# A change to a kernel

A Trainium2 kernel in raw Bass. Each change is traced through the code before it is run; then its result is given, and at the end why.

## The inputs

From the reference program:

~~~python
kernel_name = 'mk_flamingo_gated_d4_seqx_r8_5f686c'
~~~

The reference program's inputs, by name, type and shape:

~~~text
x: float32 [8, 128, 512]
ctx_4096: float32 [8, 128, 512]
mask_BxSxS2_bk0: bool [8, 128, 128]
g_xattn: float32 [4]
g_ffn: float32 [4]
L0_xattn_position_bias: float32 [32, 128, 128]
L0_xattn_ln_weight: float32 [512]
L0_xattn_w_q: float32 [4096, 512]
L0_xattn_w_k: float32 [4096, 512]
L0_xattn_w_v: float32 [4096, 512]
L0_xattn_w_out: float32 [512, 4096]
L0_ffn_W_base: float32 [512, 512]
L0_ffn_b_base: float32 [512]
L0_ffn_W_router: float32 [8, 512]
L0_ffn_A_stack: float32 [8, 16, 512]
L0_ffn_B_stack: float32 [8, 512, 16]
L1_xattn_Wq: float32 [1536, 512]
L1_xattn_Wk: float32 [384, 512]
L1_xattn_Wv: float32 [384, 512]
L1_xattn_Wo: float32 [512, 1536]
L1_ffn_W_base: float32 [512, 512]
L1_ffn_b_base: float32 [512]
L1_ffn_W_gate: float32 [8, 512]
L1_ffn_A: float32 [8, 16, 512]
L1_ffn_B: float32 [8, 512, 16]
L2_xattn_Wq: float32 [512, 512]
L2_xattn_bq: float32 [512]
L2_xattn_Wk: float32 [512, 512]
L2_xattn_bk: float32 [512]
L2_ffn_weight_q: int32 [512, 512]
L2_ffn_scale: float32 [512, 8]
L2_ffn_zp: float32 [512, 8]
L2_ffn_bias: float32 [512]
L3_xattn_Wq: float32 [512, 512]
L3_xattn_bq: float32 [512]
L3_xattn_Wk: float32 [512, 128]
L3_xattn_bk: float32 [128]
L3_xattn_Wv: float32 [512, 128]
L3_xattn_bv: float32 [128]
L3_xattn_Wo: float32 [512, 512]
L3_xattn_bo: float32 [512]
L3_ffn_w_gate: float32 [256, 512]
L3_ffn_s_wgate: float32 [256]
L3_ffn_w_up: float32 [256, 512]
L3_ffn_s_wup: float32 [256]
L3_ffn_w_down: float32 [512, 256]
L3_ffn_s_wdown: float32 [512]
L3_ffn_inv_gate: float32 [512]
L3_ffn_inv_up: float32 [512]
L3_ffn_inv_inter: float32 [256]
~~~

## The kernel

This version passes the check below. Parts that the changes do not touch are left out, as marked.

~~~python
from contextlib import ExitStack
import concourse.bass as bass
from concourse import mybir
F32 = mybir.dt.float32
F32R = mybir.dt.float32r
BF16 = mybir.dt.bfloat16
U8 = mybir.dt.uint8
U32 = mybir.dt.uint32
I32 = mybir.dt.int32
ALU = mybir.AluOpType
ACT = mybir.ActivationFunctionType
AX_X = mybir.AxisListType.X
P = 128
NB = 8
# ... lines 15 to 22 left out
NHP = H0 // 2
# ... lines 24 to 40 left out
UNITS = 12
PASSES = ((0, 0), (0, 1), (1, 0))
def build(nc, A, out):
    with ExitStack() as ctx:
        sems = {}
        def S(name):
            if name not in sems:
                sems[name] = ctx.enter_context(nc.semaphore(name))
            return sems[name]
# ... lines 50 to 264 left out
        def _(sp):
# ... lines 266 to 269 left out
            def load_bias(n, par):
                if not (isinstance(n, int) and n < 2):
                    sp.wait_ge(S("s_added"), 4 * (n - 1))
                sp.dma_start(pbias[:, par], A["pbias"][n].rearrange("h q k -> q h k")).then_inc(S(f"pb{par}_ld"), 16)
# ... lines 274 to 289 left out
            def step(n, par):
# ... lines 291 to 294 left out
                load_bias(n + 1, 1 - par)
            with sp.Fori(0, (NHP - 2) // 2) as it:
                step(2 * it + 1, 1)
                step(2 * it + 2, 0)
            load_w("v", NHP - 1)
            load_w("o", NHP - 1)
            sp.wait_ge(S("pj"), UNITS * (NHP - 1) + 4)
# ... lines 302 to 312 left out
            sp.wait_ge(S("pj"), UNITS * NHP)
# ... lines 314 to 368 left out
        def _(pool):
# ... lines 370 to 391 left out
            with pool.Fori(0, NHP - 2) as p:
                weights(p)
            split("v", NHP - 1)
            split("o", NHP - 2)
            split("o", NHP - 1)
# ... lines 397 to 471 left out
                    if u in (0, 2):
                        add_bias(L3X, i, tb["x3"], (u // 2,))
                    if u == 1 and not last:
                        rsqrt(NPAIR * (L3X - 1) + i + 1)
                    if u == 3 and not first:
                        f3_rsqrt(i - 1)
                    if u >= G3 and not first:
                        f3_smooth(i - 1, (u - G3) // 2, u % 2)
                    if u >= G3 and last:
                        c = u - G3
                        pool.wait_ge(S("wf_hi"), c + 2)
                        e = pool.tensor_tensor(wg3p[1][:, c, :], wg3[:, c, :], wg3p[0][:, c, :].bitcast(F32), ALU.subtract)
                        if c == DC - 1:
                            e.then_inc(S("wf_lo"), 1)
            x3_pool(0, True, False)
            with pool.Fori(1, NPAIR - 1) as i:
                x3_pool(i, False, False)
            x3_pool(NPAIR - 1, False, True)
            f3_rsqrt(NPAIR - 1)
            for j in range(2):
                for w in range(2):
                    f3_smooth(NPAIR - 1, j, w)
            def f3_add(i):
                for j in range(2):
                    pool.wait_ge(S("f3_yd"), 2 * i + j + 2)
                    pool.tensor_tensor(x_res[:, 2 * i + j, :], x_res[:, 2 * i + j, :], yd[:, j, :], ALU.add).then_inc(S("res"), 1)
            pairs(pool, f3_add)
        @block.scalar
        def _(act):
            def context_chunk(c):
                act.wait_ge(S(f"c{c}_loaded"), 16)
                act.activation(cT[0][:, c, :], c_raw[:, c, :], ACT.Copy).then_inc(S("c_hi"), 1)
            def round_w(m, n, used, count):
                act.wait_ge(S(f"w{m}_ld"), 16 * (n + 1))
                if used:
                    act.wait_ge(S(used), count)
                act.activation(w_part[m][0][:], w_stage[m][:], ACT.Copy).then_inc(S(f"w{m}_hi"), 1)
            def store_unit(p, par, u, order):
                act.wait_ge(S("pj"), UNITS * p + order + 1)
                src = bank(order if isinstance(p, int) and p == 0 and order < 4 else order % 2)
                if u < 8:
                    t = qT if u < 4 else kT
                    h, half = (u % 4) // 2, u % 2
                    act.activation(t[:, par, h, half * 512:(half + 1) * 512], src, ACT.Copy).then_inc(S("pj_out"), 1)
                else:
                    v = u - 8
                    act.activation(vA[:, par, 2 * v:2 * v + 2, :], src.rearrange("p (b n) -> p b n", b=2),
                                   ACT.Copy).then_inc(S("pj_out"), 1)
            round_w("k", 0, None, 0)
            for c in range(DC):
                context_chunk(c)
            round_w("v", 0, None, 0)
            act.wait_ge(S("c_lo"), DC)
            for u in range(4, 8):
                store_unit(0, 0, u, u - 4)
            round_w("q", 0, None, 0)
            for u in range(8, 12):
                for b in (2 * (u - 8), 2 * (u - 8) + 1):
                    act.wait_ge(S("xw_ready"), b + 1)
                    act.activation(xT[0][:, :, b * P:(b + 1) * P], xw[b % 4], ACT.Copy).then_inc(S("x_hi"), 1)
                store_unit(0, 0, u, u - 4)
            act.wait_ge(S("g_loaded"), 48)
            act.activation(gates[:], gates[:], ACT.Tanh).then_inc(S("gates_ready"), 1)
            round_w("k", 1, "pj", 4)
            act.wait_ge(S("xr_used"), NB)
            for u in range(3):
                store_unit(0, 0, u, u + 8)
            round_w("q", 1, "pj", 12)
            store_unit(0, 0, 3, 11)
            def exps(p, g):
                act.wait_ge(S("m_ready"), 4 * p + g + 1)
                for t in range(4):
                    e = act.activation(sA[:, g % 2, t, :], sA[:, g % 2, t, :], ACT.Exp, bias=nmA[:, g % 2, t:t + 1],
                                       scale=-1.0, accum_out=smA[:, g % 2, t:t + 1])
                e.then_inc(S("e_done"), 1)
            def store_pT(p, g):
                act.wait_ge(S("tp"), 4 * p + g + 1)
                act.activation(pTA[:, g % 2, :], bank(4), ACT.Copy).then_inc(S("pT_ready"), 1)
            def store_at(p, g):
# ... lines 551 to 566 stand in the diff
                store_at(p, 0)
                unit(3)
                store_pT(p, 1)
                unit(4)
# ... lines 571 to 578 stand in the diff
                unit(6)
                exps(p, 3)
                store_at(p, 2)
                unit(7)
                store_pT(p, 3)
                unit(8)
                store_at(p, 3)
                unit(9)
                if last_q:
# ... lines 588 to 598 stand in the diff
                    src, t = bank(j).rearrange("p (c t) -> p c t", c=DC), slice(j * P, (j + 1) * P)
                    if L in WHOLE:
                        act.activation(xnT[:, :, t], src, ACT.Copy).then_inc(S("xnT_ready"), 1)
                    if L in PARTS:
                        act.activation(xnTp[0][:, :, t], src, ACT.Copy).then_inc(S("xnT_hi"), 1)
            def high(part, raw, name):
                act.activation(part[:], raw, ACT.Copy).then_inc(S(name + "_hi"), 1)
            def context_high(n):
                act.wait_ge(S("cT_ld"), 16 * (n + 1))
                high(cTpp[0], cTp[:], "cT")
            def store_next(L, i, last):
                store_xnT(L + 1 if last else L, 0 if last else i + 1)
            def ffn_act(L):
                second = int(L == L1F)
                def body(i, last):
                    for j in range(2):
                        act.wait_ge(S("ffn_top"), NB * second + 2 * i + j + 1)
                        act.activation(e2[:, j, :], m8[:, j, 0:1], ACT.Exp, bias=m8[:, j, 1:2], scale=-1.0)\
                           .then_inc(S("ffn_e2"), 1)
                    for j in range(2):
                        act.wait_ge(S("ffn_hst"), NB * second + 2 * i + j + 1)
                        act.activation(hsT[:, j, :], bank(2 + j)[:, 256:256 + P], ACT.Copy).then_inc(S("ffn_hsT"), 1)
                    store_next(L, i, last)
                return body
            def x1_act(i, last):
                for c in range(NCH):
                    act.wait_ge(S("k1_mm"), NCH * i + c + 1)
                    src = bank(2 + c).rearrange("p (s b t) -> p b s t", s=2, b=2)
                    act.activation(k1[:, c].rearrange("p b (s t) -> p b s t", s=2), src[0:HD1], ACT.Copy)
                    act.activation(k1[c * BLK:(c + 1) * BLK, G1 - 1].rearrange("p b (s t) -> p b s t", s=2), src[HD1:P],
                                   ACT.Copy).then_inc(S("k1_ready"), 1)
                def queries(kv, c0, c1):
                    act.wait_ge(S("q1_mm"), 8 * i + 2 * kv + c0 // 2 + 1)
                    src = bank(6 + c0 // 2).rearrange("p (c t) -> p c t", c=2)
                    act.activation(q1[:, kv % 2, c0:c1, :], src[0:HD1, 0:c1 - c0], ACT.Copy, scale=float(HD1) ** -0.5)
                    for c in range(c0, c1):
                        e = act.activation(q1[c * BLK:(c + 1) * BLK, kv % 2, G1 - 1, :], src[HD1:P, c - c0], ACT.Copy,
                                           scale=float(HD1) ** -0.5)
                    e.then_inc(S("q1_ready"), 1)
                def probs(kv, b):
                    act.wait_ge(S("x1_max"), 8 * i + 2 * kv + b + 1)
                    s = banks2[1 + b][:].rearrange("p a (h k) -> p (a h) k", h=2)
                    for h in range(G1):
                        e = act.activation(p1[:, b, h, :], s[:, h, :], ACT.Exp, bias=nm[:, b, h:h + 1],
                                           accum_out=sm[:, b, h:h + 1])
                        if h % 2:
                            e.then_inc(S("x1_e"), 1)
                def probsT(kv, b):
                    for t in range(2):
                        act.wait_ge(S("x1_tp"), 2 * (8 * i + 2 * kv + b) + t + 1)
                        act.activation(pT1[:, t, :], bank(t), ACT.Copy).then_inc(S("x1_pT_hi"), 1)
                queries(0, 0, 2)
                queries(0, 2, NCH)
                def attended(kv, b):
                    act.wait_ge(S("x1_pv"), 8 * i + 2 * kv + b + 1)
                    src, t = bank(2 + 2 * b).rearrange("p (h t) -> p h t", h=G1), slice(b * P, (b + 1) * P)
                    act.activation(at1[0:HD1, NCH * kv:NCH * kv + NCH, t], src[0:HD1, 0:NCH], ACT.Copy)
                    if b == 1:
                        for c in range(NCH):
                            e = act.activation(at1[HD1:P, NCH * kv + c, t], src[c * BLK:(c + 1) * BLK, G1 - 1], ACT.Copy)
                        e.then_inc(S("x1_at1"), 1)
                for kv in range(KV1):
                    probs(kv, 0)
                    probs(kv, 1)
                    for b in range(2):
                        probsT(kv, b)
                        if kv + 1 < KV1:
                            queries(kv + 1, 2 * b, min(2 * b + 2, NCH))
                        attended(kv, b)
                if not last:
                    context_high(i + 1)
                store_next(L1X, i, last)
            def x2_queries(i):
                for c in range(DC):
                    if c % 2 == 0:
                        act.wait_ge(S("q2_mm"), 2 * i + c // 2 + 1)
                    e = act.activation(q2[:, c, :], bank(2 + c // 2)[:, (c % 2) * PT2:(c % 2 + 1) * PT2], ACT.Identity,
                                       bias=bq2[:, c:c + 1], scale=float(D) ** -0.5)
# ... lines 677 to 775 left out
        def _(pe):
            pe.sem_inc(S("o_done"), 1)
            pe.wait_ge(S("const_ready"), 1)
            def unit(p, par, u, order):
                if not (isinstance(p, int) and p == 0):
                    pe.wait_ge(S("pj_out"), UNITS * p + order - 1)
# ... lines 782 to 786 left out
                    h, half = (u % 4) // 2, u % 2
                    n = 0
                    for c in range(DC):
                        for l, r in PASSES:
                            mm = pe.matmul(dst, w[l][:, c, h * P:(h + 1) * P], t[r][:, c, half * 512:(half + 1) * 512],
                                           start=n == 0, stop=n == 3 * DC - 1)
                            n += 1
                else:
                    for k in range(2):
                        b, n = 2 * (u - 8) + k, 0
                        for c in range(DC):
                            for l, r in PASSES:
                                mm = pe.matmul(dst[:, k * PT2:(k + 1) * PT2], cT[l][:, c, b * P:(b + 1) * P],
                                               wv_["v"][r][:, c, :], start=n == 0, stop=n == 3 * DC - 1)
                                n += 1
                mm.then_inc(S("pj"), 1)
            pe.wait_ge(S("wk_lo"), 1)
            for c in range(DC):
                pe.wait_ge(S("c_lo"), c + 1)
                for u in range(4):
                    h, half = u // 2, u % 2
                    for n, (l, r) in enumerate(PASSES):
                        mm = pe.matmul(bank(u), wv_["k"][l][:, c, h * P:(h + 1) * P],
                                       cT[r][:, c, half * 512:(half + 1) * 512], start=c == 0 and n == 0,
                                       stop=c == DC - 1 and n == len(PASSES) - 1)
                    if c == DC - 1:
                        mm.then_inc(S("pj"), 1)
            for u in range(8, 12):
                for b in (2 * (u - 8), 2 * (u - 8) + 1):
                    pe.wait_ge(S("xr_ready"), b + 1)
                    if b >= 2:
                        pe.wait_ge(S("xw_ready"), b - 1)
                    for c in range(DC):
                        mm = pe.transpose(bank(4 + b % 2)[:, c * P:(c + 1) * P], xr[:, b, c * P:(c + 1) * P], ident[:])
                    mm.then_inc(S("xr_used"), 1)
                if u == 8:
                    pe.wait_ge(S("wv_lo"), 1)
                unit(0, 0, u, u - 4)
            pe.wait_ge(S("wq_lo"), 1)
            for u in range(4):
                pe.wait_ge(S("x_split"), NB // 2 * (u % 2 + 1))
                unit(0, 0, u, u + 8)
            def head_pair(p, par, hold=False, last=False):
                def proj_unit(u):
                    if u % 4 == 0:
                        pe.wait_ge(S(f"w{'qkv'[u // 4]}_lo"), p + 2)
                    unit(p + 1, 1 - par, u, u)
                def scores(g):
                    if g == 2:
                        pe.wait_ge(S("pj_out"), UNITS * (p + 1))
                    for t in range(4):
                        b = 4 * (g % 2) + t
                        mm = pe.matmul(bank(2 + g % 2)[:, t * P:(t + 1) * P], qT[:, par, g // 2, b * P:(b + 1) * P],
                                       kT[:, par, g // 2, b * P:(b + 1) * P], start=True, stop=True)
                    mm.then_inc(S("s_done"), 1)
                def turn(g):
                    pe.wait_ge(S("p_ready"), 4 * p + g + 1)
                    for t in range(4):
                        mm = pe.transpose(bank(4)[:, t * P:(t + 1) * P], sA[:, g % 2, t, :], ident[:])
                    mm.then_inc(S("tp"), 1)
                def attend(g):
                    pe.wait_ge(S("pT_ready"), 4 * p + g + 1)
                    pe.wait_ge(S("at_lo"), 4 * p + g + 1)
                    for t in range(4):
                        b = 4 * (g % 2) + t
                        mm = pe.matmul(bank(5)[:, t * P:(t + 1) * P], vA[:, par, b, (g // 2) * P:(g // 2 + 1) * P],
                                       pTA[:, g % 2, t * P:(t + 1) * P], start=True, stop=True)
                    mm.then_inc(S("pv"), 1)
                def out_products(p, b0, b1):
                    for b in range(b0, b1):
                        if isinstance(p, int) and p == NHP - 1 and b >= 2:
                            pe.wait_ge(S("res"), b - 1)
                        else:
                            pe.wait_ge(S("o_added"), NB * p + b + 1)
                        n = 0
                        for h in range(2):
                            for l, r in PASSES:
                                mm = pe.matmul(bank(6 + b % 2), atT[l][:, h, b * P:(b + 1) * P], wo_[r][:, h, :],
# ... lines 865 to 894 stand in the diff
                proj_unit(0)
                proj_unit(1)
                turn(0)
                proj_unit(2)
                attend(0)
                proj_unit(3)
                scores(2)
                turn(1)
                proj_unit(4)
                attend(1)
                proj_unit(5)
                scores(3)
                turn(2)
                proj_unit(6)
                attend(2)
                proj_unit(7)
                turn(3)
                proj_unit(8)
                attend(3)
# ... lines 914 to 920 stand in the diff
                head_pair(2 * it + 1, 1)
            head_pair(NHP - 2, 0, hold=True)
            head_pair(NHP - 1, 1, last=True)
            def turn_half(L, i, j):
                pe.wait_ge(S("xn_ready"), NB * (L - 1) + 2 * i + j + 1)
                for c in range(DC):
                    mm = pe.transpose(bank(j)[:, c * P:(c + 1) * P], xn[:, j, c * P:(c + 1) * P], ident[:])
                mm.then_inc(S("tr"), 1)
            def turn_xn(L, i):
                for j in range(2):
                    turn_half(L, i, j)
            def turn_next(L, i, last):
                turn_xn(L + 1 if last else L, 0 if last else i + 1)
            def wait_xnT(L, i, j):
                pe.wait_ge(S("xnT_ready"), NB * WHOLE[L] + 2 * i + j + 1)
            def wait_parts(L, i, j):
                pe.wait_ge(S("xnT_lo"), NB * PARTS[L] + 2 * i + j + 1)
            def split_product(dst, w, x, c0=0, c1=DC):
                for c in range(c0, c1):
                    for n, (l, r) in enumerate(PASSES):
                        mm = pe.matmul(dst, w(l, c), x(r, c), start=c == 0 and n == 0,
                                       stop=c == DC - 1 and n == len(PASSES) - 1)
                return mm
            def ffn_pe(L, f):
                w, second = ffn[f], int(L == L1F)
                def body(i, last):
                    for j in range(2):
                        wait_xnT(L, i, j)
                        for c in range(DC):
                            mm = pe.matmul(bank(2 + j)[:, 0:NE + P], xnT[:, c, j * P:(j + 1) * P], w["ra"][:, c, :],
                                           start=c == 0, stop=c == DC - 1)
                        mm.then_inc(S("ffn_ra"), 1)
                    for j in range(2):
                        pe.wait_ge(S("res"), NB * L + 2 * i + j - 1)
                        for c in range(DC):
                            pe.matmul(bank(4 + j), xnT[:, c, j * P:(j + 1) * P], w["base"][:, c, :],
                                      start=c == 0, stop=False)
                    for j in range(2):
                        pe.wait_ge(S("ffn_hs"), NB * second + 2 * i + j + 1)
                        pe.transpose(bank(2 + j)[:, 256:256 + P], hs[:, j, :], ident[:]).then_inc(S("ffn_hst"), 1)
                    turn_next(L, i, last)
                    for j in range(2):
                        pe.wait_ge(S("ffn_hsT"), NB * second + 2 * i + j + 1)
                        pe.matmul(bank(4 + j), hsT[:, j, :], w["up"][:], start=False, stop=True).then_inc(S("ffn_out"), 1)
                pe.wait_ge(S("ffn_ld"), 64 * (second + 1))
                pairs_ahead(pe, body)
            def x1_pe(i, last):
                wait_parts(L1X, i, 1)
                for s, t in ((1, xnTp), (0, cTpp)):
                    if s == 0:
                        pe.wait_ge(S("cT_lo"), i + 1)
                    for n in range(NCH):
                        if s == 1 and n == 2:
                            pe.wait_ge(S("res"), NB * L1X)
                        mm = split_product(bank(2 + n)[:, s * PT2:(s + 1) * PT2], lambda l, c: wk1[l][:, c, n * P:(n + 1) * P],
                                           lambda r, c: t[r][:, c, :])
                        if s == 0:
                            mm.then_inc(S("k1_mm"), 1)
                def queries(kv, k0, k1, c0=0, c1=DC):
                    for k in range(k0, k1):
                        n = (NCH * kv + k) * P
                        mm = split_product(bank(6 + k // 2)[:, (k % 2) * PT2:(k % 2 + 1) * PT2],
                                           lambda l, c: wq1[l][:, c, n:n + P], lambda r, c: xnTp[r][:, c, :], c0, c1)
                        if k > 0 and c1 == DC:
                            mm.then_inc(S("q1_mm"), 1)
                pe.wait_ge(S("res"), NB * L1X + 2 * i)
                pe.wait_ge(S("wq1_lo"), 1)
                queries(0, 0, NCH)
                for s, t in enumerate((cTpp, xnTp)):
                    for b in range(2):
                        if 2 * b + s < NCH:
                            pe.wait_ge(S("k1_lo"), NCH * i + 2 * b + s + 1)
                        mm = split_product(bank(2 + 2 * b + s)[:, 0:KV1 * HD1], lambda l, c: t[l][:, c, b * P:(b + 1) * P],
                                           lambda r, c: wv1[r][:, c, :])
                        mm.then_inc(S("v1_mm"), 1)
                def scores(kv, b):
                    q, k = (q1[:, kv % 2], q1_lo[:, kv % 2]), (k1[:, kv], k1_lo[kv])
                    for h in range(G1):
                        if h % 2 == 0 and b == 0:
                            pe.wait_ge(S("q1_lo"), 8 * i + 2 * kv + h // 2 + 1)
                        for n, (l, r) in enumerate(PASSES):
                            mm = pe.matmul(bank(2 + 2 * b + h // 2)[:, (h % 2) * PT2:(h % 2 + 1) * PT2],
                                           q[l][:, h, b * P:(b + 1) * P], k[r][:, b, :], start=n == 0,
                                           stop=n == len(PASSES) - 1)
                    mm.then_inc(S("x1_s"), 1)
                def turn(kv, b):
                    n = 8 * i + 2 * kv + b
                    pe.wait_ge(S("x1_p"), n + 1)
                    for s in range(2):
                        for h in range(G1):
                            mm = pe.transpose(bank(s)[:, h * P:(h + 1) * P], p1[:, b, h, s * P:(s + 1) * P], ident[:])
                        mm.then_inc(S("x1_tp"), 1)
# ... lines 1013 to 1030 left out
                for kv in range(KV1):
                    for b in range(2):
# ... lines 1033 to 1036 left out
                        scores(kv, b)
# ... lines 1038 to 1044 left out
                    for b in range(2):
                        turn(kv, b)
# ... lines 1047 to 1117 left out
            def x3_pe(i, first, last):
# ... lines 1119 to 1125 left out
                def scores(u):
                    j, g = u // G3, u % G3
                    for half in range(2):
                        pe.matmul(banks2[2 - u % 2][:, half, :], q3[:, g, j * P:(j + 1) * P],
                                  kbd[:, j, 4 * half:4 * half + 4, :], start=True, stop=True).then_inc(S("x3_s"), 1)
                def turn(u):
                    for half in range(2):
                        pe.wait_ge(S(f"x3_p{half}"), U3 * i + u + 1)
                        for h in range(4):
                            mm = pe.transpose(bank(half)[:, h * P:(h + 1) * P], p3[:, u % 3, 4 * half + h, :], ident[:])
                        mm.then_inc(S("x3_tp"), 1)
# ... lines 1137 to 1150 left out
                scores(0)
                pe.wait_ge(S("q3_ready"), 2 * i + 2)
                scores(1)
                if not first:
                    x3_project(i - 1, 1)
                for u in range(U3):
                    turn(u)
                    if u + 2 < U3:
                        scores(u + 2)
# ... lines 1160 to 1232 left out
        def _(dve):
            dve.sem_inc(S("at_lo"), 1)
# ... lines 1235 to 1254 left out
                                     op1=ALU.mult).then_inc(S("a_var"), 1)
            dve.wait_ge(S("a_rstd"), 1)
            for b in range(NB):
                dve.tensor_scalar(xr[:, b, :], x_res[:, b, :], mv[:, b, 0:1], rr[:, b:b + 1], ALU.subtract,
                                  ALU.mult).then_inc(S("xr_ready"), 1)
            dve.wait_ge(S("g_loaded"), 48)
            def x_lo(b):
                dve.wait_ge(S("x_hi"), b + 1)
                dve.tensor_tensor(xT[1][:, :, b * P:(b + 1) * P], xw[b % 4], xT[0][:, :, b * P:(b + 1) * P].bitcast(F32),
                                  ALU.subtract).then_inc(S("x_split"), 1)
            for b in range(NB):
                dve.wait_ge(S("xr_used"), b + 1)
                if b >= 4:
                    dve.wait_ge(S("x_split"), b - 3)
                dve.tensor_tensor(xw[b % 4], bank(4 + b % 2).rearrange("p (c t) -> p c t", c=DC),
                                  ln_w[:].unsqueeze(2).to_broadcast([P, DC, P]), ALU.mult).then_inc(S("xw_ready"), 1)
                if b >= 1:
                    x_lo(b - 1)
            x_lo(NB - 1)
            dve.wait_ge(S("m_loaded"), 16)
            dve.tensor_scalar(madd[:], mask_raw, -1.0, BIG, ALU.add, ALU.mult)
            dve.wait_ge(S("a_rstd"), 2)
            for b in range(NB):
                dve.tensor_scalar(x_res[:, b, :], x_res[:, b, :], mv[:, b, 0:1], rstd[:, b:b + 1], ALU.subtract, ALU.mult)
            dve.drain()
            dve.wait_ge(S("wq_hi"), 2)
            dve.tensor_tensor(w_part["q"][1][:], w_stage["q"][:], w_part["q"][0][:].bitcast(F32),
                              ALU.subtract).then_inc(S("wq_lo"), 1)
            def ln_stats(b0, k=0, done="var_ready", j0=0):
                for j in range(j0, 2):
                    dve.bn_stats(stat[:, k + j, :], x_res[:, b0 + j, :])
                dve.drain()
                for j in range(2):
                    dve.bn_aggr(mv[:, k + j, :], stat[:, k + j, :])
                dve.drain()
                dve.tensor_scalar(ve[:, k:k + 2], mv[:, k:k + 2, 1], EPS, None, ALU.add).then_inc(S(done), 1)
            def ln_apply(n, b0):
                dve.wait_ge(S("rstd_ready"), n + 1)
                if not (isinstance(n, int) and n == 0):
                    dve.wait_ge(S("tr"), 2 * n)
                for j in range(2):
                    dve.tensor_scalar(xn[:, j, :], x_res[:, b0 + j, :], mv[:, j, 0:1], rstd[:, j:j + 1],
                                      ALU.subtract, ALU.mult).then_inc(S("xn_ready"), 1)
            def head_pair(p, par, it, hold=False, last=False):
                def scores(g):
                    s, h, hb = sA[:, g % 2], g // 2, g % 2
                    if g == 0:
                        dve.wait_ge(S(f"pb{par}_ld"), 16 * (it + 1))
                    dve.wait_ge(S("s_done"), 4 * p + g + 1)
                    dve.tensor_tensor(s, bank(2 + g % 2).rearrange("p (t k) -> p t k", t=4),
                                      pbias[:, par, h, :].unsqueeze(1).to_broadcast([P, 4, P]), ALU.add)\
                       .then_inc(S("s_added"), 1)
                    dve.drain()
                    for t in range(4):
                        e = dve.tensor_tensor_reduce(out=s[:, t, :], in0=s[:, t, :], in1=madd[:, 4 * hb + t, :], scale=-1.0,
                                                     scalar=0.1 * BIG, op0=ALU.add, op1=ALU.min,
                                                     accum_out=nmA[:, g % 2, t:t + 1])
                    e.then_inc(S("m_ready"), 1)
                def norm(g):
                    dve.wait_ge(S("e_done"), 4 * p + g + 1)
                    dve.tensor_scalar(rsA[:, g % 2], smA[:, g % 2], SUM_FLOOR, None, ALU.max)
                    dve.drain()
                    dve.reciprocal(rsA[:, g % 2], rsA[:, g % 2])
                    dve.drain()
                    for t in range(4):
                        e = dve.tensor_scalar(sA[:, g % 2, t, :], sA[:, g % 2, t, :], rsA[:, g % 2, t:t + 1], None, ALU.mult)
                    e.then_inc(S("p_ready"), 1)
                def rest(g):
                    dve.wait_ge(S("at_hi"), 4 * p + g + 1)
                    at = slice((g % 2) * 512, (g % 2 + 1) * 512)
                    dve.tensor_tensor(atT[1][:, g // 2, at], bank(5), atT[0][:, g // 2, at].bitcast(F32), ALU.subtract)\
                       .then_inc(S("at_lo"), 1)
                def add_out(p, b):
                    dve.wait_ge(S("o_done"), NB * p + b + 2)
                    dve.tensor_tensor(x_res[:, b, :], bank(6 + b % 2), x_res[:, b, :], ALU.add).then_inc(S("o_added"), 1)
                if last:
                    scores(0)
                    scores(1)
# ... lines 1333 to 1351 stand in the diff
                    norm(0)
                    for g in range(1, 4):
                        scores(g)
                        norm(g)
                        rest(g - 1)
                if last:
                    def begin_sum(b):
                        dve.scalar_tensor_tensor(out=x_res[:, b, :], in0=x_res[:, b, :], scalar=gates[:, 0:1],
                                                 in1=x_raw[:, b, :], op0=ALU.mult, op1=ALU.add)
                    dve.wait_ge(S("x_again"), 32)
                    for b in range(NB // 2):
                        begin_sum(b)
                    rest(3)
                    for b in range(NB // 2, NB):
                        begin_sum(b)
                    dve.drain()
                    for b in range(NB):
                        dve.wait_ge(S("o_done"), NB * p + b + 2)
                        dve.scalar_tensor_tensor(out=x_res[:, b, :], in0=bank(6 + b % 2), scalar=gates[:, 0:1],
                                                 in1=x_res[:, b, :], op0=ALU.mult, op1=ALU.add).then_inc(S("res"), 1)
                        if b == 3:
                            ln_stats(0)
                        if b == 5:
                            ln_apply(0, 0)
                else:
                    rest(3)
                    if not hold:
                        for b in range(NB):
                            add_out(p, b)
            with dve.Fori(0, (NHP - 2) // 2) as it:
                head_pair(2 * it, 0, it)
                head_pair(2 * it + 1, 1, it)
            head_pair(NHP - 2, 0, (NHP - 2) // 2, hold=True)
            dve.wait_ge(S("gates_ready"), 1)
            dve.wait_ge(S("tb_ld"), 48)
            for k, g in (("f0", 4), ("f1", 5), ("f2", 6)):
                e = dve.tensor_scalar(tb[k][:], tb[k][:], gates[:, g:g + 1], None, ALU.mult)
            e.then_inc(S("tb_ready"), 1)
            head_pair(NHP - 1, 1, (NHP - 2) // 2, last=True)
            def next_stats(i):
                ln_stats(2 * i + 2 if not isinstance(i, int) else (2 * i + 2) % NB)
            def next_apply(L, i):
                ln_apply(NPAIR * (L - 1) + i + 1, 2 * i + 2 if not isinstance(i, int) else (2 * i + 2) % NB)
            def part_lo(L, i, j):
                if L in PARTS:
                    dve.wait_ge(S("xnT_hi"), NB * PARTS[L] + 2 * i + j + 1)
                    t = slice(j * P, (j + 1) * P)
                    dve.tensor_tensor(xnTp[1][:, :, t], bank(j).rearrange("p (c t) -> p c t", c=DC),
                                      xnTp[0][:, :, t].bitcast(F32), ALU.subtract).then_inc(S("xnT_lo"), 1)
            def next_lo(L, i, last):
                for j in range(2):
                    part_lo(L + 1 if last else L, 0 if last else i + 1, j)
            def update(i, j, src, gate, add):
                dve.scalar_tensor_tensor(out=x_res[:, 2 * i + j, :], in0=src, scalar=gates[:, gate:gate + 1], in1=add,
                                         op0=ALU.mult, op1=ALU.add).then_inc(S("res"), 1)
            def ffn_dve(L, gate, scaling):
                second = int(L == L1F)
                def body(i, last):
                    next_stats(i)
                    for j in range(2):
                        dve.wait_ge(S("ffn_ra"), NB * second + 2 * i + j + 1)
                        dve.tensor_copy(lg[:, j, :], bank(2 + j)[:, 0:NE])
                    dve.drain()
                    for j in range(2):
                        dve.max(m8[:, j, :], lg[:, j, :]).then_inc(S("ffn_top"), 1)
                    dve.drain()
                    for j in range(2):
                        dve.max_index(i8[:, j, :], m8[:, j, :], lg[:, j, :])
                    dve.drain()
                    dve.tensor_copy(idxf[:], i8[:, :, 0:2])
                    dve.wait_ge(S("ffn_e2"), NB * second + 2 * i + 2)
                    dve.tensor_scalar(tw[:, :, 2:3], e2[:], 1.0, None, ALU.add)
                    dve.drain()
                    dve.reciprocal(tw[:, :, 0:1], tw[:, :, 2:3])
                    dve.drain()
                    dve.tensor_tensor(tw[:, :, 1:2], tw[:, :, 0:1], e2[:], ALU.mult)
                    dve.drain()
                    for j in range(2):
# ... lines 1430 to 1454 left out
            def x1_dve(i, last):
# ... lines 1456 to 1487 left out
                def norm(kv, b):
                    for h in range(G1):
                        if h % 2 == 0:
                            dve.wait_ge(S("x1_e"), 2 * (8 * i + 2 * kv + b) + h // 2 + 1)
                            dve.reciprocal(rs[:, b, h:h + 2], sm[:, b, h:h + 2])
                            dve.drain()
                        e = dve.tensor_scalar(p1[:, b, h, :], p1[:, b, h, :], rs[:, b, h:h + 1], None, ALU.mult)
                    e.then_inc(S("x1_p"), 1)
# ... lines 1496 to 1506 left out
                for kv in range(KV1):
                    row_max(kv, 0)
                    row_max(kv, 1)
                    norm(kv, 0)
                    norm(kv, 1)
# ... lines 1512 to 1756 left out
def kernel(**inputs):
# ... lines 1758 to 1760 left out
    I = {k: np.asarray(v) for k, v in inputs.items()}
# ... lines 1762 to 1765 left out
    def heads(w):
        return w.reshape(NHP, 2 * P, DC, P).transpose(0, 3, 2, 1).reshape(NHP, P, DC * 2 * P)
# ... lines 1768 to 1774 left out
    arrays = {
# ... lines 1776 to 1778 left out
        "pbias": I["L0_xattn_position_bias"].reshape(NHP, 2, P, P), "ln_w": columns(I["L0_xattn_ln_weight"]),
        "w0q": heads(I["L0_xattn_w_q"]), "w0k": heads(I["L0_xattn_w_k"]), "w0v": heads(I["L0_xattn_w_v"]),
        "w0o": I["L0_xattn_w_out"].T.reshape(NHP, 2, P, D).transpose(0, 2, 1, 3).reshape(NHP, P, 2 * D),
# ... lines 1782 to 1809 left out
~~~

## The check

Each version is built for the chip and then run in the instruction-level simulator with its race detector on. The run must end, and the outputs must be finite and agree with the reference within bounds. A version can fail by a data race, a semaphore race, a deadlock, NaN or inf, wrong values, a read of memory that it has not written, or a refusal by the build. The simulator fills memory that was never written with NaN and refuses most reads of bytes that still belong to an earlier tile. The race detector takes semaphore waits and drains, with what follows from them, as order. Queue order serves between TensorE's matmuls and transposes, except in the row-tile case below; on another engine it does not order a compute instruction's write after an earlier compute instruction's read, whatever the distance. It also counts as data races, when nothing orders them, two engines on one PSUM bank and 32-partition quadrant, reads included; two matmuls from different row tiles of one tiling mode into one bank and quadrant; and two Pool instructions in which different Q7 cores both read or both write the same 16 partitions, the cores being counted from each operand's start partition. A wait on an engine's compute instruction covers its earlier compute instructions. Most reads of SBUF or PSUM bytes last written under another tensor's name are refused, padding included.

## Change 1, to the kernel above

~~~diff
--- before.py
+++ after.py
@@ -551,16 +551,14 @@
                 act.wait_ge(S("pv"), 4 * p + g + 1)
                 act.activation(atT[0][:, g // 2, (g % 2) * 512:(g % 2 + 1) * 512], bank(5), ACT.Copy)\
                    .then_inc(S("at_hi"), 1)
-            def head_pair(p, par, proj, last_q):
+            def head_pair(p, par, last_q):
                 def unit(u):
-                    if proj:
-                        store_unit(p + 1, 1 - par, u, u)
+                    store_unit(p + 1, 1 - par, u, u)
+                exps(p, 0)
                 unit(0)
-                exps(p, 0)
                 unit(1)
-                if proj:
-                    round_w("v", p + 1, "pj", UNITS * p + 12)
-                    round_w("o", p, "o_done", NB * p + 1)
+                round_w("v", p + 1, "pj", UNITS * p + 12)
+                round_w("o", p, "o_done", NB * p + 1)
                 store_pT(p, 0)
                 unit(2)
                 exps(p, 1)
@@ -571,8 +569,6 @@
                 exps(p, 2)
                 store_at(p, 1)
                 unit(5)
-                if not proj:
-                    round_w("o", p, "o_done", NB * p + 1)
                 if last_q:
                     round_w("q", p + 2, "pj", UNITS * (p + 1) + 4)
                 store_pT(p, 2)
@@ -588,11 +584,25 @@
                     round_w("k", p + 2, "pj", UNITS * (p + 1) + 8)
                 unit(10)
                 unit(11)
+            def last_pair(p):
+                exps(p, 0)
+                exps(p, 1)
+                store_pT(p, 0)
+                exps(p, 2)
+                store_at(p, 0)
+                store_pT(p, 1)
+                store_at(p, 1)
+                store_pT(p, 2)
+                exps(p, 3)
+                store_at(p, 2)
+                round_w("o", p, "o_done", NB * p + 1)
+                store_pT(p, 3)
+                store_at(p, 3)
             with act.Fori(0, (NHP - 2) // 2) as it:
-                head_pair(2 * it, 0, True, True)
-                head_pair(2 * it + 1, 1, True, True)
-            head_pair(NHP - 2, 0, True, False)
-            head_pair(NHP - 1, 1, False, False)
+                head_pair(2 * it, 0, True)
+                head_pair(2 * it + 1, 1, True)
+            head_pair(NHP - 2, 0, False)
+            last_pair(NHP - 1)
             def store_xnT(L, i):
                 for j in range(2):
                     act.wait_ge(S("tr"), NB * (L - 1) + 2 * i + j + 1)
@@ -865,30 +875,33 @@
                                                start=n == 0, stop=n == 5)
                                 n += 1
                         mm.then_inc(S("o_done"), 1)
-                def wait_out(p):
-                    pe.wait_ge(S("at_lo"), 4 * p + 5)
+                def wait_out(p, n):
+                    pe.wait_ge(S("at_lo"), 4 * p + (5 if n == NB else 4))
                     pe.wait_ge(S("wo_lo"), p + 1)
                 pe.wait_ge(S("pj_out"), UNITS * (p + 1) - 2)
                 if last:
                     scores(0)
                     scores(1)
-                    wait_out(p - 1)
+                    wait_out(p - 1, NB)
                     out_products(p - 1, 0, 3)
                     turn(0)
+                    scores(2)
                     out_products(p - 1, 3, 4)
                     attend(0)
-                    scores(2)
+                    turn(1)
                     out_products(p - 1, 4, 6)
-                    turn(1)
-                    out_products(p - 1, 6, 8)
+                    scores(3)
                     attend(1)
-                    scores(3)
+                    out_products(p - 1, 6, 7)
                     turn(2)
+                    out_products(p - 1, 7, NB)
                     attend(2)
                     turn(3)
                     attend(3)
-                    wait_out(p)
-                    out_products(p, 0, NB)
+                    wait_out(p, NB // 2)
+                    out_products(p, 0, NB // 2)
+                    wait_out(p, NB)
+                    out_products(p, NB // 2, NB)
                     return
                 scores(0)
                 scores(1)
@@ -914,7 +927,7 @@
                 for u in range(9, 12):
                     proj_unit(u)
                 if not hold:
-                    wait_out(p)
+                    wait_out(p, NB)
                     out_products(p, 0, NB)
             with pe.Fori(0, (NHP - 2) // 2) as it:
                 head_pair(2 * it, 0)
@@ -1333,19 +1346,19 @@
                     add_out(p - 1, 0)
                     norm(0)
                     add_out(p - 1, 1)
+                    norm(1)
                     add_out(p - 1, 2)
-                    norm(1)
+                    scores(2)
                     add_out(p - 1, 3)
-                    scores(2)
                     rest(0)
                     add_out(p - 1, 4)
+                    norm(2)
                     add_out(p - 1, 5)
-                    norm(2)
-                    add_out(p - 1, 6)
-                    add_out(p - 1, 7)
                     scores(3)
                     rest(1)
+                    add_out(p - 1, 6)
                     norm(3)
+                    add_out(p - 1, 7)
                     rest(2)
                 else:
                     scores(0)
~~~

### Trace

1. The diff, hunk by hunk.
   - ACT `head_pair`: `proj` is dropped, `exps(p, 0)` moves ahead of `unit(0)`, and the `not proj` rounding of wo goes. Touches sA, nmA, smA, `e_done`, `pj_out`.
   - ACT `last_pair`: new order of exps, store_pT, store_at and one `round_w("o", ...)`. Touches sA, banks 4 and 5, pTA, atT[0], `at_hi`, `wo_hi`.
   - PE `wait_out(p, n)`: threshold 4p+4 or 4p+5 on `at_lo`.
   - PE `last` branch: scores, turns, attends and out_products are interleaved anew. Touches banks 2 to 7, sA, pTA, atT.
   - PE non-last branch: `wait_out(p, NB)`, the same threshold as before.
   - DVE `last` branch: norm, add_out, scores and rest are reordered. Touches rsA, sA, x_res, atT[1].

2. ACT `head_pair`: can `exps(p, 0)` first block the units? It waits `m_ready` >= 4p+1. That comes from DVE scores(0), which needs `s_done`, and PE issues `scores(0)` before `proj_unit(0)`. PE's earlier wait, `pj_out >= UNITS * (p + 1) - 2`, counts stores of the previous trip. DVE may still be in add_out of the previous pair, which needs only PE products issued before these scores. This closes: there is no cycle. The pairs below NHP-1 always had `proj` true, so the dropped conditionals change nothing there.

3. Last pair, p = NHP-1, sA and banks 2 and 3. Does PE `scores(2)` overwrite bank 2 while DVE scores(0) reads it? `turn(0)` waits `p_ready` >= 4p+1 from norm(0), which follows both DVE scores(0) and scores(1), so banks 2 and 3 are both free. Does DVE scores(2) overwrite sA slot 0 under turn(0)? It waits `s_done` >= 4p+3, and PE's scores(2) comes after turn(0), whose completion that wait covers. For slot 1, `scores(3)` comes after `turn(1)`, so the same holds.

4. smA, nmA and rsA. exps(2) writes smA slot 0 after `m_ready` 4p+3; DVE norm(0) stands before scores(2), so its read is ordered. nmA slot 0 is rewritten by scores(2) after norm(0) waited on `e_done` 4p+1, which covers its reader exps(0). norm(2) rewrites rsA slot 0 after norm(0)'s reads, and the `dve.drain()` in scores(2) stands between. norm(3) against norm(1) also has drains between. These close.

5. Banks 4 and 5 and pTA. New PE order: turn(0), attend(0), turn(1), attend(1), turn(2), attend(2), turn(3), attend(3). Each `attend(g)` waits `pT_ready` 4p+g+1, so ACT has left bank 4 before the next turn. store_pT(2) rewrites pTA slot 0 after `tp` 4p+3, which comes after attend(0). Bank 5: attend(g) waits `at_lo` 4p+g+1; with the initial increment, for g = 1 that is 4p+2, meaning rest(0) is complete, and rest follows `at_hi`. This closes.

6. Deadlock question in the last pair. out 3 is followed by attend(0), which needs store_pT(0); ACT gives it after exps(1). turn(1) needs norm(1), which DVE issues before add_out(2). DVE add_out(3) needs out 3, rest(0) needs store_at(0), and ACT's exps(2) before that needs DVE scores(2), issued earlier. out 4 and 5 need earlier add_outs. scores(3) on DVE follows add_out(5) and PE's scores(3). out 6 needs add_out(4), and turn(2) needs norm(2), both reachable. out 7 needs add_out(5). norm(3) needs exps(3), which follows store_pT(2) from turn(2). No cycle appears.

7. The tail. `wait_out(p, NB // 2)` gives `at_lo` >= 4p+4, so rest(0), rest(1) and rest(2) are done: head 0 whole, head 1 blocks 0 to 3. Products for b = 0..3 read exactly those. For b >= 2 PE waits `res`, which DVE raises after rest(3); that needs attend(3), already issued. Blocks 4 to 7 wait for 4p+5. `round_w("o", p, "o_done", NB * p + 1)`: `o_done` starts at 1, so this value means all eight products of p-1 are over before wo's high part is rewritten. This closes.

8. atT. The writer is `atT[0][:, g // 2, (g % 2) * 512:(g % 2 + 1) * 512]`, with no index for the pair, so pair p overwrites what `out_products(p - 1, ...)` reads as `atT[l][:, h, b * P:(b + 1) * P]`. Which products must be over before each store?
   - g = 0 writes head 0, columns 0:512, i.e. blocks 0 to 3. PE has out 0..3 before attend(0), and store_at(0) waits `pv` >= 4p+1. Ordered.
   - g = 1 writes head 0, columns 512:1024, i.e. blocks 4 to 7. store_at(1) waits `pv` >= 4p+2, raised by attend(1). In the new order attend(1) comes after `out_products(p - 1, 4, 6)` but before `out_products(p - 1, 6, 7)` and `out_products(p - 1, 7, NB)`. Formerly `out_products(p - 1, 6, 8)` preceded attend(1).

9. Does another wait hold store_at(1) back until products 6 and 7 have read columns 768:1024 of head 0? On ACT ahead of it stand exps(0), exps(1), store_pT(0), exps(2), store_at(0), store_pT(1). The largest thresholds are `m_ready` 4p+3, `tp` 4p+2 and `pv` 4p+1, none depending on out 6 or 7. The `o_done` wait stands later, after store_at(2). In the other direction, out 6 waits only `o_added`, reached by add_out(4), and out 7 by add_out(5); neither follows `at_hi` for g = 1. So ACT's write and PE's reads are unordered both ways.

10. The low half is hit too. DVE rest(1) writes `atT[1][:, 0, 512:1024]` after `at_hi` 4p+2, and stands before add_out(6). Nothing there waits for out 6 or out 7, and PASSES reads l = 1. The Trainium skill's big-picture page says engines run in parallel and meet only through semaphores, so PE's queue place gives no order against ACT or DVE.

11. Weighing. The remaining places close, including waits and deadlock. The fault in steps 8 to 10 exists on every schedule, since no path of semaphores links the accesses. If the write lands first, blocks 6 and 7 would mix attention of two pairs and give wrong values, but the unordered accesses come earlier. The forecast is a data race on atT between ACT's store_at(1), or DVE's rest(1), and PE's output products for blocks 6 and 7 of pair NHP-2.

Verdict before the run: it fails with a data race (chance of passing: 3 in 100).

### Result

The version failed with a data race.

~~~text
RaceCondition: Single-core race (core 0)
WRITE(atT0) without proper synchronization with prior op READ(atT0) which is PE instruction #4566, but this WRITE is only synchronized with PE instructions through #4564.
Prior Instruction I-3572 :  PE Matmult out=[dt.float32@banks3_set:[[1024, 128], [1, 512]]] in=[dt.float32r@w_o1_set:[[1024, 128], [1, 512]], dt.float32r@atT0_set+768:[[2048, 128], [1, 128]]] start_tensor_calc=False stop_tensor_calc=False tile_size=(128, 128) tile_position=(0, 0) 
Current Instruction I-1142 : ACT Activation wait:S[pv]>=62 out=[dt.float32r@atT0_set+512:[[2048, 128], [1, 512]]] in=[dt.float32@banks2_set+512:[[1024, 128], [1, 512]], 0, 1, 0] func=ActivationFunctionType.Copy  update:S[at_hi]++1
~~~

## Trying a fix

Steps 8 and 9 found it. The ACT write at `atT0_set+512` on `pv` >= 62 is store_at(1) with p = 15. PE's unordered read at +768 is block 6, head 0, of pair 14. Products 6 and 7 must precede `attend(1)`; step 10's `atT[1]` then follows too.

~~~diff
--- before.py
+++ after.py
@@ -892,8 +892,7 @@
                     out_products(p - 1, 4, 6)
                     scores(3)
+                    out_products(p - 1, 6, NB)
                     attend(1)
-                    out_products(p - 1, 6, 7)
                     turn(2)
-                    out_products(p - 1, 7, NB)
                     attend(2)
                     turn(3)
~~~

`pv` 4p+2 now follows all eight old products, so store_at(1), and rest(1) through `at_hi`, are ordered after their reads. The new risk is a deadlock: product 7 waits for add_out(5), behind norm(2) and rest(0). Those need scores(2), exps(2) and attend(0), all issued earlier, and nothing from attend(1). Keeping turn(2) after attend(1) also protects bank 4. A fault elsewhere, hidden by the first, is the remaining doubt. Chance of passing: 93 in 100.

The patched version passed the check.

The run confirms that the patched version passes; it was not run on a chip. The patch cures the fault and gives up the placing of product 6 between `attend(1)` and `turn(2)` and of product 7 between `turn(2)` and `attend(2)`. "must precede `attend(1)`" is too strong: an `o_done` wait ahead of the store could also supply the order. "product 7 waits for add_out(5)" rests on two initial `o_added` increments, likely on left-out lines. No hunk was tested alone.

## Why change 1 failed

The check's rule decides: a write needs a path of semaphores from an earlier read on another engine. Before change 1, `out_products(p - 1, 6, 8)` ahead of `attend(1)` gave that path through `pv`, since, by the Trainium skill's TensorE page, matmuls complete in program order. Its overview page calls unsynced concurrent access a real hazard, so a chip could mix two pairs' attention.

The trace in hindsight. The forecast was right. Steps 8 and 9 decided it and hold: the message confirms the high half, for block 6. Step 10's low-half race, `rest(1)` on `atT[1]`, is not named by the message. In the patched version `rest(1)` waits `at_hi`, which follows `pv`, which now follows both products. Steps 6 and 9 say that out 6 needs `add_out(4)` and out 7 `add_out(5)`; this assumes two initial increments of `o_added`, likely on left-out lines. Step 7 does not cover wo's low part, as the body of `split` is left out. Its "exactly those" is too wide: products 0 to 3 read blocks 0 to 3 of both heads, not head 0 whole. Step 2's "previous trip" should be the previous pair, which for odd p lies in the same trip.

To carry over. When the compute instructions of one engine are reordered around the one whose semaphore releases another engine's overwrite of a buffer they read, check that every read of the old contents is issued before that signalling compute instruction, or is covered by another wait ahead of the overwrite.
